# A change to a kernel

A Trainium2 kernel in raw Bass. Each change is traced through the code before it is run; then its result is given, and at the end why.

## The inputs

From the reference program:

~~~python
kernel_name = 'mk_perceiver_d2_seqx_r8_da69f1'
~~~

The reference program's inputs, by name, type and shape:

~~~text
x: float32 [2, 128, 128]
ctx_1024: float32 [2, 2048, 128]
mask_Bx1xSxS2_ff0: float32 [2, 1, 128, 2048]
L0_xattn_wq: float32 [128, 16, 8]
L0_xattn_wk: float32 [128, 16, 8]
L0_xattn_wv: float32 [128, 16, 8]
L0_xattn_wo: float32 [16, 8, 128]
L0_attn_W_dq: float32 [64, 128]
L0_attn_W_uq: float32 [128, 64]
L0_attn_W_dkv: float32 [64, 128]
L0_attn_W_uk: float32 [128, 64]
L0_attn_W_uv: float32 [128, 64]
L0_attn_W_o: float32 [128, 128]
L0_ffn_W: float32 [8, 128, 128]
L0_ffn_b: float32 [8, 128]
L0_ffn_logits: float32 [8]
L0_ffn_u: float32 [8]
L1_xattn_Wq: float32 [128, 128]
L1_xattn_Wk: float32 [128, 128]
L1_xattn_Wv: float32 [128, 128]
L1_xattn_Wo: float32 [128, 128]
L1_xattn_bo: float32 [128]
L1_attn_attn_w: float32 [384, 128]
L1_attn_attn_b: float32 [384]
L1_attn_out_w: float32 [128, 128]
L1_attn_out_b: float32 [128]
L1_ffn_router_weight: float32 [16, 128]
L1_ffn_e_bias: float32 [16]
L1_ffn_gate_w: float32 [16, 64, 128]
L1_ffn_up_w: float32 [16, 64, 128]
L1_ffn_down_w: float32 [16, 128, 64]
L1_ffn_sh_gate_w: float32 [128, 128]
L1_ffn_sh_up_w: float32 [128, 128]
L1_ffn_sh_down_w: float32 [128, 128]
~~~

## The kernel

This version passes the check below. Parts that the changes do not touch are left out, as marked.

~~~python
from contextlib import ExitStack
import numpy as np
import concourse.bass as bass
from concourse import mybir
F32 = mybir.dt.float32
BF16 = mybir.dt.bfloat16
U16 = mybir.dt.uint16
U32 = mybir.dt.uint32
I32 = mybir.dt.int32
ALU = mybir.AluOpType
ACT = mybir.ActivationFunctionType
AX = mybir.AxisListType
P = 128
B = 2
H = 16
HD = P // H
SK = 2048
# ... lines 18 to 20 left out
PARTS = 3
SLOTS = [(0, 0), (0, 1), (0, 2), (1, 0), (1, 1), (2, 0)]
K_TIMES = [sum(kp == part for kp, _ in SLOTS) for part in range(PARTS)]
K_LOADS = 2 * PARTS
HR = len(SLOTS) * HD
HOFF = 64
VW = HD + 1
VP = 32
# ... lines 29 to 31 left out
E = 16
FB = E * 64 // P
FB1 = FB + 1
GROUPS = 4
SCALE = float(HD) ** -0.5
BIG = 3.0e38
BIGHALF = 2.0e38
EPS = 1e-5
ROUTED_SCALE = 2.5
PK_A = dict(x=0, wk0=256, ident=384, wq0=512, wv0=640, wo0=768)
# ... lines 42 to 49 stand in the diff
PK_R_W = 544
# ... lines 51 to 58 stand in the diff
        sems = {}
        def S(name):
            if name not in sems:
                sems[name] = ctx.enter_context(nc.semaphore(name))
            return sems[name]
        bank = ctx.enter_context(nc.psum_tensor("bank", [P, 8, 512], F32))
        kscr = nc.dram_tensor("k_scratch", (2, B, PARTS, H, HD, SK), BF16, kind="Internal").ap()
        wA = sb("wA", [P, PK_A_W])
        wB = sb("wB", [P, PK_B_W])
        wC = sb("wC", [64, PK_C_W])
        wR = sb("wR", [1, PK_R_W])
        wM = sb("wM", [P, PK_M_W])
        ctxT_s = sb("ctxT_s", [P, B * SK])
        mask_s = sb("mask_s", [P, B, SK])
# ... lines 73 to 78 stand in the diff
        kpair = [sb(f"kpair{i}", [P, SK], BF16) for i in range(U)]
        q_rows = sb("q_rows", [P, NP, B * P], BF16)
        q_rest = sb("q_rest", [P, B * P])
        q_parts = sb("q_parts", [P, PARTS, B * P], BF16)
# ... lines 83 to 88 left out
        o_rec = sb("o_rec", [P, B, H])
# ... lines 90 to 100 left out
        xnT = sb("xnT", [P, B * P])
        dead_v = v_all[0][:, :, :, :, :].rearrange("p b k h w -> p (b k h w)")
        kexp = dead_v[:, 0:B * 4 * P].rearrange("p (b j k) -> p b j k", b=B, j=4)
# ... lines 104 to 112 stand in the diff
        w_g = sb("w_g", [P, P])
        w_gT = sb("w_gT", [P, P])
# ... lines 115 to 120 left out
        wsel = sb("wsel", [P, P])
        bsel = sb("bsel", [P, P])
# ... lines 123 to 129 stand in the diff
        r_six = sb("r_six", [P, B * GROUPS, 6])
        r_gs = sb("r_gs", [P, B, 8])
# ... lines 132 to 141 left out
        comb_parts = sb("comb_parts", [P, B, PARTS, E], BF16)
        combT = sb("combT", [PARTS * E, B * P], BF16)
# ... lines 144 to 150 stand in the diff
            return wB[:, PK_B[k]:PK_B[k] + w]
        def C_(k):
# ... lines 153 to 155 left out
        ident = A_("ident")
        ones_row = R_("ones")
        sel_o = B_("sel_o", 18)
        WK = [A_("wk0"), B_("wk1")]
        WV = [A_("wv0"), B_("wv1")]
        WQ = [A_("wq0"), B_("wq1")]
        WO = [A_("wo0"), B_("wo1")]
        def heads_ps(b):
            return bank[:, 7 - b, 256:256 + H * 9].rearrange("p (h c) -> p h c", c=9)
# ... lines 165 to 172 left out
        def _(sp):
            sp.dma_start(wA[:, 0:PK_A1_W], packA[:, 0:PK_A1_W]).then_inc(S("in_A"), 16)
            sp.dma_start(ctxT_s[:, 0:1024], ctxT[:, 0:1024]).then_inc(S("in_ctx0"), 16)
            sp.dma_start(wA[:, PK_A1_W:PK_A_W], packA[:, PK_A1_W:PK_A_W]).then_inc(S("in_A2"), 16)
            sp.dma_start(ctxT_s[:, 1024:2048], ctxT[:, 1024:2048]).then_inc(S("in_ctx1"), 16)
            sp.dma_start(selq[:, :].bitcast(U16), selq_d).then_inc(S("in_selq"), 16)
            for b in range(B):
                sp.dma_start(mask_s[:, b, :], mask[b, 0, :, :]).then_inc(S(f"in_mask{b}"), 16)
# ... lines 181 to 183 left out
            def store_k(l, b, half):
                sp.wait_ge(S("k_low"), 8 * l + 4 * b + 2 * half + 2)
# ... lines 186 to 189 left out
            def load_k(l, p, b, u):
                for a in range(2):
                    row = a * HOFF
                    for kp in range(PARTS):
# ... lines 194 to 196 left out
                        sp.dma_start(kpair[u][row:row + times * HD, :], src).then_inc(S(f"k_loaded{u}"), 16)
                        row += times * HD
            def cross_k(l, n):
                if n % NP == 0:
                    sp.wait_ge(S(f"k_stored{n // NP}"), 16 * 2 * PARTS * (l + 1))
                if l or n >= U:
                    sp.wait_ge(S("b_done"), 8 * (NN * l + n - U + 1))
                elif n == 0:
                    sp.wait_ge(S("k_ones"), U)
# ... lines 206 to 210 left out
            sp.dma_start(wB[:, :], packB).then_inc(S("in_B"), 16)
# ... lines 212 to 216 left out
            sp.dma_start(biases[:, :, :].rearrange("p k d -> p (k d)"),
                         packR[0:1, PK_R["bo1"]:PK_R["bo1"] + 3 * P].to_broadcast([P, 3 * P])).then_inc(S("in_bias"), 16)
            sp.dma_start(wC[:, :], packC).then_inc(S("in_C"), 16)
            for n in range(8, NN):
# ... lines 221 to 226 stand in the diff
            sp.dma_start(bsel[:, :], ffnb[bass.ds(idx, 1), :].to_broadcast([P, P])).then_inc(S("in_sel"), 16)
            for half in range(2):
# ... lines 229 to 236 left out
            sp.wait_ge(S("y_ready"), 2)
            sp.dma_start(out.rearrange("b t d -> t b d"), x).then_inc(S("out_done"), 16)
            sp.wait_ge(S("out_done"), 16)
# ... lines 240 to 245 stand in the diff
            def norm(ph):
                pool.wait_ge(S(f"{ph}_var"), 1)
                pool.tensor_tensor(y0[:, :], ve[:, :], mhalf[:, :], ALU.pow).then_inc(S(f"{ph}_y0"), 1)
            def prep_k(l, c):
                pool.wait_ge(S("k_mid"), 4 * l + c + 1)
                cols = slice(c * 512, (c + 1) * 512)
                pool.tensor_tensor(kparts[:, 2, cols], k_rest[c][:, :], kparts[:, 1, cols], ALU.subtract) \
                    .then_inc(S("k_low"), 1)
            def split_k(l, i):
                cols = slice((4 + i) * 512, (5 + i) * 512)
                done = 3 * (4 * l + i)
                pool.wait_ge(S("k_staged"), 4 * l + i + 1)
                pool.wait_ge(S("k_low"), 8 * l + 4 + i)
                if l and i == 0:
                    pool.wait_ge(S("k_stored1"), 16 * 2 * PARTS)
                pool.tensor_copy(kparts[:, 0, cols], s_sb[:, i, :]).then_inc(S("k_pool"), 1)
                pool.wait_ge(S("k_pool"), done + 1)
                pool.tensor_tensor(k_rest[i][:, :], s_sb[:, i, :], kparts[:, 0, cols], ALU.subtract) \
                    .then_inc(S("k_pool"), 1)
                pool.wait_ge(S("k_pool"), done + 2)
                pool.tensor_copy(kparts[:, 1, cols], k_rest[i][:, :]).then_inc(S("k_pool"), 1)
                pool.wait_ge(S("k_pool"), done + 3)
                pool.tensor_tensor(kparts[:, 2, cols], k_rest[i][:, :], kparts[:, 1, cols], ALU.subtract) \
                    .then_inc(S("k_low"), 1)
            def cross(l):
                g0 = NN * l
                for n in range(NN):
# ... lines 273 to 278 left out
                    pool.wait_ge(S("m_high"), g + 1)
                    pool.tensor_tensor(m3[:, :, HR + 1], negm[n % 2][:, :], m3[:, :, HR], ALU.subtract) \
# ... lines 281 to 304 stand in the diff
            pool.tensor_copy(ident_b[:, :], ident).then_inc(S("idents"), 1)
            for c in range(4):
# ... lines 307 to 311 left out
            pool.wait_ge(S("pv_done"), 4 * NN)
            pool.memset(v32, 0.0).then_inc(S("v32_zero"), 1)
# ... lines 314 to 325 stand in the diff
                pool.wait_ge(S("f_weight"), f // 2 + 1)
                pool.tensor_tensor(f_h[:, f, :], f_h[:, f, :], f_c[:, f, :], ALU.mult).then_inc(S("f_scaled"), 1)
        @block.scalar
        def _(act):
            act.dma_start(wR[:, :], packR).then_inc(S("in_R"), 16)
            chain = [0]
            def link(ins):
                chain[0] += 1
                ins.then_inc(S("act_link"), 1)
                act.wait_ge(S("act_link"), chain[0])
            def copy(dst, src, scale=1.0):
                return act.activation(dst, src, ACT.Copy, scale=scale)
            def prep_k(l, c):
                act.wait_ge(S("k_proj"), 4 * l + c + 1)
                if l and c == 0:
                    act.wait_ge(S("k_stored0"), 16 * 2 * PARTS)
                copy(kparts[:, 0, c * 512:(c + 1) * 512], bank[:, k_bank(l, c), :]).then_inc(S("k_high"), 1)
            def stage_k(l, i):
                act.wait_ge(S("k_ramp"), 4 * l + i + 1)
                copy(s_sb[:, i, :], bank[:, RAMP_BANK[i], :]).then_inc(S("k_staged"), 1)
            def prep_v(l, c):
                act.wait_ge(S("v_proj"), 4 * l + c + 1)
                copy(v_all[l][:, 0, c * 4:c * 4 + 4, :, 0:HD],
                     bank[:, v_bank(l, c), :].rearrange("p (k h d) -> p k h d", k=4, h=H)).then_inc(S("v_copied"), 1)
            def side_v(l, i):
                act.wait_ge(S("v_side"), 8 * l + i + 1)
                copy(v_all[l][:, 1, 2 * i:2 * i + 2, :, 0:HD],
                     bank[:, 6, 256:512].rearrange("p (k h d) -> p k h d", k=2, h=H)).then_inc(S("v_sided"), 1)
            def norm(ph):
                act.wait_ge(S(f"{ph}_xnTp"), 1)
                copy(xnT[:, :], bank[:, 0, 0:256]).then_inc(S(f"{ph}_xnT"), 1)
            def query(l):
                act.wait_ge(S("q_proj"), l + 1)
                copy(q_parts[:, 0, :], bank[:, 1, 0:256], SCALE).then_inc(S("q_high"), 1)
            def cross(l):
# ... lines 361 to 365 left out
                def put_qe(n):
                    act.wait_ge(S("qe_rows"), g0 + n + 1)
                    copy(q_exp[n % 2][:, :], bank[:, 6, 0:P]).then_inc(S("qe_put"), 1)
                def take_o(n):
                    act.wait_ge(S("pv_done"), 4 * (g0 + n + 1))
                    copy(o_sb[n % 2][:, :], bank[:, 7, 0:P]).then_inc(S("o_taken"), 1)
                def exp_unit(n, j):
# ... lines 373 to 375 left out
                    act.activation(probs[:, j % 4, :], bank[:, 4 + j % 2, :], ACT.Exp).then_inc(S("exp_done"), 1)
# ... lines 377 to 392 left out
                            prep_k(1, k1_after[n, j])
                take_o(NN - 1)
# ... lines 395 to 429 stand in the diff
            act.wait_ge(S("in_R"), 16)
            link(act.activation(gum[:, 0:8], R_("u", 8), ACT.Ln))
            act.activation(gum[:, 8:16], gum[:, 0:8], ACT.Ln, scale=-1.0).then_inc(S("gum_ln"), 1)
            act.wait_ge(S("gum_shift"), 1)
            act.activation(gum[:, 24:32], gum[:, 16:24], ACT.Exp).then_inc(S("gum_exp"), 1)
# ... lines 435 to 441 left out
            for c in range(4):
                prep_v(0, c)
            act.wait_ge(S("gum_lse"), 1)
            act.activation(gum[:, 62:63], gum[:, 33:34], ACT.Exp, scale=-1.0)
            act.wait_ge(S("in_mask1"), 16)
            act.activation(s_sb[:, 0:4, :].rearrange("p w n -> p (w n)"), mask_s[:, 1, :], ACT.Abs,
                           accum_out=flag_f[:, 1:2]).then_inc(S("mask1_sum"), 1)
# ... lines 449 to 463 left out
            act.activation(r_e[:, :, :], bank[:, 1, 0:2 * E].rearrange("p (b e) -> p b e", b=B),
                           ACT.Exp, scale=-1.0).then_inc(S("r_exp"), 1)
            def tanh(f):
                act.wait_ge(S("f_done"), f + 1)
                act.activation(f_t[:, f, :], bank[:, 3 + f % 4, 0:256], ACT.Tanh, scale=0.5) \
# ... lines 469 to 472 left out
            copy(combT[:, :], bank[0:PARTS * E, 2, 0:256]).then_inc(S("combT"), 1)
            for f in range(4, FB1):
                tanh(f)
                if f - 4 < FB // 2:
                    act.wait_ge(S("rep_done"), f - 3)
                    copy(f_c[:, 2 * f - 8:2 * f - 6, :], bank[:, r_bank(f - 4), :].rearrange("p (i t) -> p i t", i=2)) \
                        .then_inc(S("f_weight"), 1)
        @block.vector
        def _(dve):
            chain = [0]
            def link(ins):
                chain[0] += 1
                ins.then_inc(S("dve_link"), 1)
                dve.wait_ge(S("dve_link"), chain[0])
            V = nc.vector
# ... lines 488 to 494 stand in the diff
            dve.wait_ge(S("set_up"), 1)
            def fold(step):
# ... lines 497 to 506 left out
            def norm(ph, before=None, after=None):
# ... lines 508 to 513 left out
                V.tensor_scalar(ve[:, :], mv[:, :, 1], EPS, None, ALU.add).then_inc(S(f"{ph}_var"), 1)
# ... lines 515 to 520 left out
                for b in range(B):
                    V.tensor_scalar(xn[:, b, :], x[:, b, :], mv[:, b, 0:1], rstd[:, b:b + 1],
                                    ALU.subtract, ALU.mult).then_inc(S(f"{ph}_xn"), 1)
# ... lines 524 to 540 left out
            def cross(l):
# ... lines 542 to 550 left out
                def negate(n):
# ... lines 552 to 554 left out
                    V.tensor_reduce(negm[n % 2][:, :], mx[n % 2][:, :, :].rearrange("p w a -> p a w"), AX.X, ALU.max,
                                    negate=True).then_inc(S("neg_done"), 1)
                def divide():
                    dve.wait_ge(S("o_heads"), g0 + NN)
                    for b in range(B):
                        V.reciprocal(o_rec[:, b, :], heads_ps(b)[:, :, HD]).then_inc(S("o_rec"), 1)
# ... lines 561 to 569 left out
                for w in range(2):
                    maxima(1, w)
                    if w == 0:
                        negate(0)
                for n in range(NN):
# ... lines 575 to 580 left out
                    if n + 1 < NN:
                        negate(n + 1)
# ... lines 583 to 590 left out
                for b in range(B):
                    dve.wait_ge(S("o_out"), 2 * l + b + 1)
# ... lines 593 to 638 stand in the diff
                else:
                    dve.wait_ge(S("att_out"), 1)
                    link(V.tensor_tensor(x[:, :, :], bank[:, 4, 0:256].rearrange("p (b d) -> p b d", b=B), x[:, :, :],
                                         ALU.add))
            dve.wait_ge(S("in_R"), 16)
            link(V.tensor_reduce(gum[:, 34:35], R_("logits", 8), AX.X, ALU.max))
            V.tensor_scalar(gum[:, 16:24], R_("logits", 8), gum[:, 34:35], None, ALU.subtract) \
                .then_inc(S("gum_shift"), 1)
            def gum_sum():
                dve.wait_ge(S("gum_exp"), 1)
                V.tensor_reduce(gum[:, 32:33], gum[:, 24:32], AX.X, ALU.add).then_inc(S("gum_sum"), 1)
# ... lines 650 to 655 left out
            link(V.tensor_scalar(gum[:, 36:44], gum[:, 16:24], gum[:, 33:34], None, ALU.subtract))
            dve.wait_ge(S("in_mask0"), 16)
            V.tensor_scalar(s_sb[:, 4:8, :].rearrange("p w n -> p (w n)"), mask_s[:, 0, :], 0.0, None, ALU.not_equal,
                            ALU.add, accum_out=flag_f[:, 0:1])
            dve.wait_ge(S("mask1_sum"), 1)
            V.tensor_scalar(flag_f[:, 2:3], flag_f[:, 1:2], 0.0, None, ALU.not_equal).then_inc(S("flag_rows"), 1)
            dve.wait_ge(S("gum_ln"), 1)
            link(V.tensor_tensor(gum[:, 44:52], gum[:, 36:44], gum[:, 8:16], ALU.subtract))
            dve.wait_ge(S("flag_sum"), 1)
# ... lines 665 to 668 left out
            def add_bias(bias, ready):
                ready()
                link(V.tensor_tensor(x[:, :, :], x[:, :, :], bias.unsqueeze(1).to_broadcast([P, B, P]), ALU.add))
# ... lines 672 to 681 left out
            link(V.tensor_tensor(x[:, :, :], bank[:, 1, 0:256].rearrange("p (b d) -> p b d", b=B), x[:, :, :], ALU.add))
            norm("n3")
# ... lines 684 to 689 stand in the diff
            dve.wait_ge(S("r_exp"), 1)
            link(V.tensor_scalar(r_e[:, :, :], r_e[:, :, :], 1.0, None, ALU.add))
            link(V.reciprocal(r_sc[:, :, :], r_e[:, :, :]))
            link(V.tensor_tensor(r_scb[:, :, :], r_sc[:, :, :],
                                 bank[:, 1, 64:64 + E].unsqueeze(1).to_broadcast([P, B, E]), ALU.add))
            g4 = r_scb[:, :, :].rearrange("p b (g k) -> p (b g) k", k=4)
            V.tensor_tensor(r_six[:, :, 0:3], g4[:, :, 0:3], g4[:, :, 1:4], ALU.add)
            V.tensor_tensor(r_six[:, :, 3:5], g4[:, :, 0:2], g4[:, :, 2:4], ALU.add)
            link(V.tensor_tensor(r_six[:, :, 5:6], g4[:, :, 0:1], g4[:, :, 3:4], ALU.add))
            link(V.tensor_reduce(r_gs[:, :, 0:4], r_six[:, :, :].rearrange("p (b g) s -> p b g s", b=B), AX.X, ALU.max))
# ... lines 700 to 703 left out
            for b in range(B):
                last = V.match_replace(r_mr[:, b, :], r_top[:, b, :], r_gs[:, b, :], BIG)
            link(last)
            link(V.tensor_scalar(r_gm[:, :, :], r_mr[:, :, :], BIGHALF, None, ALU.is_ge))
            link(V.tensor_tensor(r_msk[:, :, :].rearrange("p b (g k) -> p b g k", k=4),
                                 r_scb[:, :, :].rearrange("p b (g k) -> p b g k", k=4),
                                 r_gm[:, :, 0:4].unsqueeze(3).to_broadcast([P, B, GROUPS, 4]), ALU.mult))
# ... lines 711 to 731 left out
            for f in range(FB1 + 1):
                if f < FB1:
# ... lines 734 to 736 left out
                    V.scalar_tensor_tensor(f_a[:, f % 2, :], f_t[:, f, :], 1.0, bank[:, 3 + f % 4, 0:256],
                                           ALU.add, ALU.mult).then_inc(S("f_silu"), 1)
# ... lines 739 to 743 left out
            for b in range(B):
                dve.wait_ge(S("down_done"), 1)
                V.tensor_tensor(x[:, b, :], bank[:, b, 0:P], x[:, b, :], ALU.add).then_inc(S("y_ready"), 1)
        @block.tensor
        def _(pe):
            T = nc.tensor
            def mm(out_, lhsT, rhs, start=True, stop=True, **kw):
                return T.matmul(out_, lhsT=lhsT, rhs=rhs, start=start, stop=stop, **kw)
            def prep_k(l, c):
                if l == 0:
                    pe.wait_ge(S(f"in_ctx{c // 2}"), 16)
                mm(bank[:, k_bank(l, c), :], WK[l], ctxT_s[:, c * 512:(c + 1) * 512]).then_inc(S("k_proj"), 1)
            def ramp_k(l, i):
# ... lines 757 to 760 left out
                mm(bank[:, RAMP_BANK[i], :], WK[l], ctxT_s[:, (4 + i) * 512:(5 + i) * 512]).then_inc(S("k_ramp"), 1)
            def v_tile(out_, l, t):
                return mm(out_, ctxT_s[:, t * P:(t + 1) * P], WV[l])
            def prep_v(l, c):
                if c >= 2:
                    pe.wait_ge(S("v_copied"), 4 * l + c - 1)
                for i in range(4):
                    last = v_tile(bank[:, v_bank(l, c), i * P:(i + 1) * P], l, 4 * c + i)
                last.then_inc(S("v_proj"), 1)
# ... lines 770 to 781 left out
            def query(l):
                mm(bank[:, 1, 0:256], WQ[l], xnT[:, :]).then_inc(S("q_proj"), 1)
# ... lines 784 to 792 left out
            def cross(l, masked):
# ... lines 794 to 806 left out
                def a_head(n, w, a):
                    rows, keys = slice(a * HOFF, (a + 1) * HOFF), slice(w * 512, (w + 1) * 512)
# ... lines 809 to 814 left out
                def b_unit(n, j):
                    k, a = j // 2, j % 2
                    rows = slice(a * HOFF, (a + 1) * HOFF)
# ... lines 818 to 886 left out
            def cross_out(l):
# ... lines 888 to 894 left out
                if l == 0:
# ... lines 896 to 898 left out
                    mm(bank[:, 4, P:2 * P], C_("w_uqT"), C_("w_dq"))
                    mm(bank[0:64, 4, 2 * P:3 * P], B_("w_uv", 64), B_("w_oT")).then_inc(S("fold1"), 1)
                pe.wait_ge(S("oT"), l + 1)
                for b in range(B):
                    last = mm(bank[:, 1 + b, 0:P], oT[:, b * P:(b + 1) * P], WO[l])
                    last.then_inc(S("o_out"), 1)
                if l == 0:
                    pe.wait_ge(S("fold1_c"), 1)
                    mm(bank[:, 5, 0:P], C_("w_dkv"), v_eff[:, :])
                    mm(bank[0:64, 5, P:2 * P], B_("w_uk", 64), w_gT[:, :]).then_inc(S("fold2"), 1)
            def self_attention(l):
                wq, wk, wv = (B_("aq"), B_("ak"), B_("av")) if l else (w_g[:, :], wk_eff[:, :], wv_eff[:, :])
                mm(bank[:, 1, 0:256], wq, xnT[:, :]).then_inc(S("q_self"), 1)
                if l == 0:
                    pe.wait_ge(S("fold3_c"), 1)
                mm(bank[:, 2, 0:256], wk, xnT[:, :]).then_inc(S("k_self"), 1)
                if l == 0:
                    pe.wait_ge(S("k_rest1"), 4 + 4)
                for b in range(B):
                    last = mm(bank[:, 3, b * P:(b + 1) * P], xnT[:, b * P:(b + 1) * P], wv)
# ... lines 919 to 964 stand in the diff
                    for b in range(B):
                        last = T.transpose(bank[:, 3, b * P:(b + 1) * P], att[:, b, :], ident)
                    last.then_inc(S("attT_p"), 1)
                    pe.wait_ge(S("attT"), 1)
                    for b in range(B):
                        last = mm(bank[:, 4, b * P:(b + 1) * P], attT[:, b * P:(b + 1) * P], B_("aoT"))
# ... lines 971 to 979 left out
            for c in range(4):
                prep_v(0, c)
            pe.wait_ge(S("q_split"), 1)
            pe.wait_ge(S("k_rest1"), 4)
# ... lines 984 to 991 stand in the diff
            pe.wait_ge(S("idents"), 1)
            entries = pe.value_load(flag_i[0:1, 0:1], min_val=0, max_val=P * B * SK)
# ... lines 994 to 998 left out
            for c in range(2):
                prep_v(1, c)
            pe.wait_ge(S("fold2_c"), 1)
# ... lines 1002 to 1010 stand in the diff
                last = mm(bank[:, 1, b * P:(b + 1) * P], xnT[:, b * P:(b + 1) * P], wsel[:, :])
            last.then_inc(S("ff_out"), 1)
# ... lines 1013 to 1022 left out
            for b in range(B):
                mm(bank[:, 1, b * E:(b + 1) * E], xnT[:, b * P:(b + 1) * P], B_("router", E))
            mm(bank[:, 1, 64:64 + E], ones_row, R_("ebias", E)).then_inc(S("r_logits"), 1)
# ... lines 1026 to 1065 left out
def constants():
    one = np.uint16(0x3F80)
    selq = np.zeros((P, 2, PARTS, P), np.uint16)
    for h in range(H):
        for s, (_, qp) in enumerate(SLOTS):
            for d in range(HD):
                selq[h * HD + d, h // 2 % 2, qp, (h % 2) * HOFF + s * HD + d] = one
    sel_o = np.zeros((P, 2, 9), np.float32)
    for t in range(4):
        for c in range(VW):
            sel_o[t * 32 + c, t // 2, c] = 1.0
    hsel = np.zeros((P, 4), np.float32)
    qsel = np.zeros((P, 4), np.float32)
    for h in range(H):
        hsel[h * HD:(h + 1) * HD, h % 4] = 1.0
        qsel[h * HD:(h + 1) * HD, h // 4] = SCALE
    rep = np.zeros((PARTS, E, FB * P), np.uint16)
# ... lines 1083 to 1094 stand in the diff
                            f["L0_xattn_wv"].reshape(P, P), f["L0_xattn_wo"].reshape(P, P)], axis=1)
    aw = f["L1_attn_attn_w"].reshape(H, 3, HD, P)
    ab = f["L1_attn_attn_b"].reshape(H, 3, HD)
    aq, ak, av = (aw[:, i].reshape(P, P).T for i in range(3))
    bq, bk, bv = (ab[:, i].reshape(P) for i in range(3))
# ... lines 1100 to 1106 stand in the diff
    down = np.concatenate([f["L1_ffn_down_w"].transpose(0, 2, 1).reshape(E * 64, P), f["L1_ffn_sh_down_w"].T], axis=0)
    packM = np.concatenate([f["L1_ffn_gate_w"].reshape(E * 64, P).T, f["L1_ffn_sh_gate_w"].T,
                            f["L1_ffn_up_w"].reshape(E * 64, P).T, f["L1_ffn_sh_up_w"].T,
# ... lines 1110 to 1116 stand in the diff
        a = np.ascontiguousarray(a)
        arrays["in_" + name] = a
        args.append(nc.dram_tensor("in_" + name, a.shape, mybir.dt.from_np(a.dtype), kind="ExternalInput").ap())
    out = nc.dram_tensor("out_0", (B, P, P), F32, kind="ExternalOutput").ap()
    perceiver_kernel(nc, *args, out)
    r = run_bass_kernel_spmd(nc, [arrays], core_ids=[0])
    return r.results[0]["out_0"]
~~~

## The check

Each version is built for the chip and then run in the instruction-level simulator with its race detector on. The run must end, and the outputs must be finite and agree with the reference within bounds. A version can fail by a data race, a semaphore race, a deadlock, NaN or inf, wrong values, a read of memory that it has not written, or a refusal by the build. The simulator fills memory that was never written with NaN and refuses most reads of bytes that still belong to an earlier tile.

## Change 1, to the kernel above

~~~diff
--- before.py
+++ after.py
@@ -42,8 +42,9 @@
 PK_A1_W = 512
 PK_A_W = 896
 PK_B = dict(wk1=0, wv1=128, wq1=256, wo1=384, w_oT=512, w_uv=640, w_uk=704, aq=768, ak=896, av=1024,
-            aoT=1152, router=1280, hsel=1296, qsel=1300, sel_o=1304, bq=1322, bk=1323)
-PK_B_W = 1324
+            aoT=1152, router=1280, hsel=1296, qsel=1300, sel_o=1304, bq=1322, bk=1323,
+            rsel=1324, fill=1328, nfill=1329, upper=1330)
+PK_B_W = 1458
 PK_C = dict(w_dq=0, w_uqT=128, w_dkv=256)
 PK_C_W = 384
 PK_R = dict(u=0, logits=8, bo1=16, bv=144, bout=272, ebias=400, ones=416)
@@ -51,8 +52,12 @@
 PK_M = dict(gate=0, up=1152, down=2304)
 PK_M_W = 3456
 K1_BANK = (0, 1, 2, 3)
-SUB_POOL = (0, 1, 3, 5)
-def perceiver_kernel(nc, packA, packB, packC, packR, packM, ffnW, ffnb, mask, ctxT, selq_d, rep_d, out):
+A_BANK = (4, 5, 6, 7)
+T_BANK = ((0, 1, 2, 3), (4, 1, 2, 3))
+NEG_BANK = (4, 5)
+PV_BANK = (0, 6)
+BACK_BANK = (7, 5)
+def perceiver_kernel(nc, packA, packB, packC, packR, packM, ffnW, ffnb, mask, ctxT, selq_d, rep_d, cm_d, out):
     with ExitStack() as ctx:
         def sb(name, shape, dt=F32):
             return ctx.enter_context(nc.sbuf_tensor(name, shape, dt))
@@ -73,6 +78,7 @@
         selq = sb("selq", [P, 2 * PARTS * P], BF16)
         rep = sb("rep", [PARTS * E, FB * P], BF16)
         ident_b = sb("ident_b", [P, P], BF16)
+        cm = sb("cm", [P, 2, P], BF16)
         kparts = sb("kparts", [P, PARTS, B * SK], BF16)
         k_rest = [sb(f"k_rest{i}", [P, 512]) for i in range(4)]
         v_all = [sb(f"v_all{l}", [P, B, KB, H, VW]) for l in range(2)]
@@ -104,9 +110,16 @@
         qexp = dead_v[:, B * 4 * P + B * H * VP:2 * B * 4 * P + B * H * VP].rearrange("p (b g q) -> p b g q", b=B, g=4)
         v32 = dead_v[:, B * 4 * P:B * 4 * P + B * H * VP].rearrange("p (b h w) -> p b h w", b=B, h=H)
         s_sb = sb("s_sb", [P, 2 * 4, 512])
-        pT = mask_s[:, :, :].rearrange("p b (w n) -> p (b w) n", n=512)
+        wide = mask_s[:, :, :].rearrange("p b (w n) -> p (b w) n", n=512)
         o_flat = sb("o_flat", [P, B, 512])
-        s_mx = sb("s_mx", [P, 8, 4])
+        q_s = sb("q_s", [P, B, P])
+        k_s = sb("k_s", [P, B, P])
+        bq_s = sb("bq_s", [P, 1])
+        s_neg = sb("s_neg", [P, B, P])
+        s_row = sb("s_row", [P, B, 4, P])
+        suf = sb("suf", [P, B, H, VW])
+        e_fill = sb("e_fill", [P, B, H])
+        o_fill = sb("o_fill", [P, B, H, VW])
         s_rec = sb("s_rec", [P, B, H])
         att = sb("att", [P, B, P])
         attT = sb("attT", [P, B * P])
@@ -123,7 +136,8 @@
         biases = sb("biases", [P, 3, P])
         flag_f = sb("flag_f", [P, 3])
         flag_i = sb("flag_i", [1, 1], I32)
-        ones_col = sb("ones_col", [P, 1])
+        ones_sq = sb("ones_sq", [P, P])
+        ones_col = ones_sq[:, 0:1]
         r_e = sb("r_e", [P, B, E])
         r_sc = sb("r_sc", [P, B, E])
         r_scb = sb("r_scb", [P, B, E])
@@ -144,7 +158,7 @@
         f_t = s_sb[:, :, :].rearrange("p w n -> p (w n)")[:, 0:FB1 * 256].rearrange("p (f t) -> p f t", t=256)
         f_h = dead_v[:, 0:FB1 * 256].rearrange("p (f t) -> p f t", t=256)
         f_a = kpair[0][:, :].bitcast(F32)[:, 0:512].rearrange("p (i t) -> p i t", i=2)
-        f_c = pT[:, 0:4, :].rearrange("p w (i t) -> p (w i) t", t=256)
+        f_c = wide[:, 0:4, :].rearrange("p w (i t) -> p (w i) t", t=256)
         def A_(k, w=P):
             return wA[:, PK_A[k]:PK_A[k] + w]
         def B_(k, w=P):
@@ -221,6 +235,7 @@
                 cross_k(0, n)
             sp.dma_start(wM[:, :], packM).then_inc(S("in_M"), 16)
             sp.dma_start(rep[:, :].bitcast(U16), rep_d).then_inc(S("in_M"), 16)
+            sp.dma_start(cm[:, :, :].rearrange("p t k -> p (t k)").bitcast(U16), cm_d).then_inc(S("in_cm"), 16)
             sp.wait_ge(S("idx"), 1)
             idx = sp.value_load(gidx[0:1, 0:1], min_val=0, max_val=7)
             sp.dma_start(wsel[:, :], ffnW[bass.ds(idx, 1), :, :]).then_inc(S("in_sel"), 16)
@@ -240,6 +255,7 @@
         @block.gpsimd
         def _(pool):
             pool.memset(mhalf[:, :], -0.5).then_inc(S("mhalf"), 1)
+            pool.memset(s_neg[:, :, :], 0.0).then_inc(S("neg_zero"), 1)
             two_ones = float(np.array([0x3F80, 0x3F80], np.uint16).view(np.float32)[0])
             for i in range(U):
                 pool.memset(kpair[i][:, :].bitcast(F32), two_ones).then_inc(S("k_ones"), 1)
@@ -281,24 +297,12 @@
                         .then_inc(S("m_rows"), 1)
                     if n < 4:
                         split_k(l, n)
-            def causal(l):
-                for w in range(8):
-                    pool.wait_ge(S("s_copied"), 8 * l + w + 1)
-                    v = s_sb[:, w, :].rearrange("p (h k) -> p h k", h=4)
-                    pool.affine_select(out=v, in_=v, compare_op=ALU.is_ge, fill=(-BIG if l == 0 else -10000.0),
-                                       base=0, pattern=[[0, 4], [-1, P]], channel_multiplier=1) \
-                        .then_inc(S("s_masked"), 1)
-                    if l and w == 2:
-                        pool.wait_ge(S("v32"), 2)
-                        pool.wait_ge(S("in_bias"), 16)
-                        v = v32[:, :, :, 0:HD]
-                        bias = biases[:, 1, :].rearrange("p (h d) -> p h d", h=H).unsqueeze(1)
-                        pool.tensor_tensor(v, v, bias.to_broadcast([P, B, H, HD]), ALU.add).then_inc(S("v_biased"), 1)
-                    if w - 1 in SUB_POOL:
-                        pool.wait_ge(S("s_max"), 8 * l + w)
-                        v = s_sb[:, w - 1, :].rearrange("p (h k) -> p h k", h=4)
-                        pool.tensor_tensor(v, v, s_mx[:, w - 1, :].unsqueeze(2).to_broadcast([P, 4, P]),
-                                           ALU.subtract).then_inc(S("s_sub_pool"), 1)
+            def bias_v():
+                pool.wait_ge(S("v32"), 2)
+                pool.wait_ge(S("in_bias"), 16)
+                v = v32[:, :, :, 0:HD]
+                bias = biases[:, 1, :].rearrange("p (h d) -> p h d", h=H).unsqueeze(1)
+                pool.tensor_tensor(v, v, bias.to_broadcast([P, B, H, HD]), ALU.add).then_inc(S("v_biased"), 1)
             pool.wait_ge(S("mhalf"), 1)
             norm("n0")
             pool.wait_ge(S("in_A"), 16)
@@ -314,12 +318,11 @@
             pool.wait_ge(S("v32_zero"), 1)
             pool.memset(v32[:, :, :, HD:HD + 1], 1.0).then_inc(S("v32_ones"), 1)
             norm("n1")
-            causal(0)
             norm("n2")
             norm("n3")
             cross(1)
             norm("n4")
-            causal(1)
+            bias_v()
             norm("n5")
             for f in range(FB):
                 pool.wait_ge(S("f_inner"), f + 1)
@@ -395,35 +398,47 @@
                 act.wait_ge(S("oT_p"), l + 1)
                 copy(oT[:, :], bank[:, 0, 0:256]).then_inc(S("oT"), 1)
             def self_attention(l):
-                def s_copy(w):
-                    act.wait_ge(S("s_done"), 8 * l + w + 1)
-                    copy(s_sb[:, w, :], bank[:, 4 + w % 4, :]).then_inc(S("s_copied"), 1)
-                def s_exp(w):
-                    done = sum(k in SUB_POOL for k in range(w + 1))
-                    if w in SUB_POOL:
-                        act.wait_ge(S("s_sub_pool"), len(SUB_POOL) * l + done)
-                    else:
-                        act.wait_ge(S("s_sub"), (8 - len(SUB_POOL)) * l + w + 1 - done)
-                    act.activation(s_sb[:, w, :], s_sb[:, w, :], ACT.Exp).then_inc(S("s_exp"), 1)
-                def p_copy(w):
-                    act.wait_ge(S("p_trans"), 8 * l + w + 1)
-                    copy(pT[:, w, :], bank[:, w % 2, :]).then_inc(S("p_copied1"), 1)
-                for w in range(8 + 8):
-                    if w < 8:
-                        s_copy(w)
-                    if w == 1:
-                        act.wait_ge(S("v_self"), l + 1)
-                        act.wait_ge(S("v32_ones"), 1)
-                        copy(v32[:, :, :, 0:HD], bank[:, 3, 0:256].rearrange("p (b h d) -> p b h d", b=B, d=HD)) \
-                            .then_inc(S("v32"), 1)
-                    if 3 <= w < 11:
-                        s_exp(w - 3)
-                    if 5 <= w < 13 and (w - 5) % 2:
-                        p_copy(w - 5)
-                    if w in (10, 13):
-                        b = (w - 5) // 8
-                        act.wait_ge(S("pv_self"), 8 * l + 4 * b + 4)
-                        copy(o_flat[:, b, :], bank[:, 2 + b, :]).then_inc(S("o_flat"), 1)
+                wide_q = bank[:, 1, 0:256].rearrange("p (b q) -> p b q", b=B)
+                wide_k = bank[:, 2, 0:256].rearrange("p (b k) -> p b k", b=B)
+                act.wait_ge(S("q_self"), l + 1)
+                if l:
+                    act.wait_ge(S("bq_s"), 1)
+                    act.activation(q_s[:, :, :], wide_q, ACT.Identity, bias=bq_s[:, :], scale=SCALE).then_inc(S("q_s"), 1)
+                    act.wait_ge(S("k_self"), l + 1)
+                    act.activation(k_s[:, :, :], wide_k, ACT.Identity, bias=B_("bk", 1)).then_inc(S("k_s"), 1)
+                else:
+                    copy(q_s[:, :, :], wide_q, SCALE).then_inc(S("q_s"), 1)
+                    act.wait_ge(S("k_self"), l + 1)
+                    copy(k_s[:, :, :], wide_k).then_inc(S("k_s"), 1)
+                act.wait_ge(S("v_self"), l + 1)
+                act.wait_ge(S("v32_ones"), 1)
+                copy(v32[:, :, :, 0:HD], bank[:, 3, 0:256].rearrange("p (b h d) -> p b h d", b=B, d=HD)) \
+                    .then_inc(S("v32"), 1)
+                if l:
+                    act.wait_ge(S("suf_done"), 1)
+                    copy(suf[:, :, :, :], bank[:, 0, 0:B * H * VW].rearrange("p (b h c) -> p b h c", b=B, c=VW)) \
+                        .then_inc(S("suf"), 1)
+                def exp_fill(b):
+                    act.wait_ge(S("s_neg"), 2 * l + b + 1)
+                    act.activation(e_fill[:, b, :].rearrange("p (g j) -> p g j", g=4),
+                                   s_neg[:, b, :].rearrange("p (g r) -> p g r", g=4)[:, :, 0:4], ACT.Exp,
+                                   bias=B_("fill", 1)).then_inc(S("e_fill"), 1)
+                def exp_group(b, g):
+                    act.wait_ge(S("st_done"), 8 * l + 4 * b + g + 1)
+                    act.activation(s_sb[:, 4 * b + g, :], bank[:, T_BANK[b][g], :], ACT.Exp).then_inc(S("s_exp"), 1)
+                def flat(b):
+                    act.wait_ge(S("pv_self"), 8 * l + 4 * b + 4)
+                    copy(o_flat[:, b, :], bank[:, PV_BANK[b], :]).then_inc(S("o_flat"), 1)
+                if l:
+                    exp_fill(0)
+                for g in range(4):
+                    exp_group(0, g)
+                flat(0)
+                if l:
+                    exp_fill(1)
+                for g in range(4):
+                    exp_group(1, g)
+                flat(1)
                 if l:
                     act.wait_ge(S("attT_p"), 1)
                     copy(attT[:, :], bank[:, 3, 0:256]).then_inc(S("attT"), 1)
@@ -488,7 +503,7 @@
             for i in range(2):
                 V.memset(m_rows[i][:, :], 0.0).then_inc(S("m_zero"), 1)
                 V.memset(v_all[i][:, :, :, :, HD:VW], 1.0).then_inc(S("v_zero"), 1)
-            V.memset(ones_col[:, :], 1.0)
+            V.memset(ones_sq[:, :], 1.0)
             V.memset(r_gs[:, :, :], -BIG)
             V.memset(r_top[:, :, :], BIG)
             V.memset(r_top4[:, :, :], BIG).then_inc(S("set_up"), 1)
@@ -593,46 +608,64 @@
                     last = V.tensor_tensor(x[:, b, :], bank[:, 1 + b, 0:P], x[:, b, :], ALU.add)
                 link(last)
             def self_attention(l, within=None):
-                bk, bq = (B_("bk", 1), B_("bq", 1)) if l else (0.0, 0.0)
-                for b in range(B):
-                    dve.wait_ge(S("q_self"), l + 1)
-                    q = bank[:, 1, b * P:(b + 1) * P].unsqueeze(1).to_broadcast([P, 4, P])
-                    V.scalar_tensor_tensor(qexp[:, b, :, :], q, bq,
-                                           B_("qsel", 4).unsqueeze(2).to_broadcast([P, 4, P]), ALU.add, ALU.mult) \
-                        .then_inc(S("qexp"), 1)
+                bk = B_("bk", 1) if l else 0.0
+                heads4 = B_("hsel", 4).unsqueeze(2).to_broadcast([P, 4, P])
+                def expand_k(b):
                     dve.wait_ge(S("k_self"), l + 1)
                     k = bank[:, 2, b * P:(b + 1) * P].unsqueeze(1).to_broadcast([P, 4, P])
-                    V.scalar_tensor_tensor(kexp[:, b, :, :], k, bk,
-                                           B_("hsel", 4).unsqueeze(2).to_broadcast([P, 4, P]), ALU.add, ALU.mult) \
-                        .then_inc(S("kexp"), 1)
-                def s_max(w):
-                    dve.wait_ge(S("s_masked"), 8 * l + w + 1)
-                    V.tensor_reduce(s_mx[:, w, :], s_sb[:, w, :].rearrange("p (h k) -> p h k", h=4), AX.X, ALU.max) \
-                        .then_inc(S("s_max"), 1)
-                def s_sub(w):
-                    dve.wait_ge(S("s_max"), 8 * l + w + 1)
-                    v = s_sb[:, w, :].rearrange("p (h k) -> p h k", h=4)
-                    V.tensor_tensor(v, v, s_mx[:, w, :].unsqueeze(2).to_broadcast([P, 4, P]), ALU.subtract) \
-                        .then_inc(S("s_sub"), 1)
-                def p_copy(w):
-                    dve.wait_ge(S("p_trans"), 8 * l + w + 1)
-                    V.tensor_copy(pT[:, w, :], bank[:, w % 2, :]).then_inc(S("p_copied0"), 1)
-                for w in range(8 + 4):
-                    if w < 8:
-                        s_max(w)
-                        if w not in SUB_POOL:
-                            s_sub(w)
-                    if w >= 4 and (w - 4) % 2 == 0:
-                        p_copy(w - 4)
-                if within:
-                    within()
-                for b in range(B):
+                    V.scalar_tensor_tensor(kexp[:, b, :, :], k, bk, heads4, ALU.add, ALU.mult).then_inc(S("kexp"), 1)
+                def expand_q(b):
+                    dve.wait_ge(S("q_s"), l + 1)
+                    V.tensor_tensor(qexp[:, b, :, :], q_s[:, b, :].unsqueeze(1).to_broadcast([P, 4, P]), heads4,
+                                    ALU.mult).then_inc(S("qexp"), 1)
+                def s_max(b):
+                    dve.wait_ge(S("sa_done"), 2 * l + b + 1)
+                    neg = s_neg[:, b, :].rearrange("p (g r) -> p g r", g=4)[:, :, 0:4]
+                    if l == 0 and b == 0:
+                        dve.wait_ge(S("neg_zero"), 1)
+                    for i in range(2):
+                        last = V.tensor_reduce(neg[:, 2 * i:2 * i + 2, :],
+                                               bank[:, 4 + 2 * i:6 + 2 * i, :].rearrange("p g (j k) -> p g j k", j=4),
+                                               AX.X, ALU.max, negate=True)
+                    if l:
+                        link(last)
+                        last = V.tensor_scalar(neg, neg, B_("nfill", 1), None, ALU.min)
+                    last.then_inc(S("s_neg"), 1)
+                def rows(b):
+                    dve.wait_ge(S("neg_t"), 2 * l + b + 1)
+                    if l:
+                        dve.wait_ge(S("st_done"), 4 * b + 4)
+                    V.tensor_tensor(s_row[:, b, :, :],
+                                    bank[:, NEG_BANK[b], 0:P].unsqueeze(1).to_broadcast([P, 4, P]),
+                                    B_("rsel", 4).unsqueeze(2).to_broadcast([P, 4, P]), ALU.mult) \
+                        .then_inc(S("s_row"), 1)
+                def finish(b):
+                    if l:
+                        dve.wait_ge(S("suf"), 1)
+                        dve.wait_ge(S("e_fill"), b + 1)
+                        link(V.tensor_tensor(o_fill[:, b, :, :], suf[:, b, :, :],
+                                             e_fill[:, b, :].unsqueeze(2).to_broadcast([P, H, VW]), ALU.mult))
                     dve.wait_ge(S("o_back"), 2 * l + b + 1)
-                    o = bank[:, 5 + b, :].rearrange("p (h w) -> p h w", w=VP)
+                    o = bank[:, BACK_BANK[b], :].rearrange("p (h w) -> p h w", w=VP)
+                    if l:
+                        link(V.tensor_tensor(o_fill[:, b, :, :], o_fill[:, b, :, :], o[:, :, 0:VW], ALU.add))
+                        o = o_fill[:, b, :, :]
                     link(V.reciprocal(s_rec[:, b, :], o[:, :, HD]))
                     V.tensor_tensor(att[:, b, :].rearrange("p (h d) -> p h d", h=H), o[:, :, 0:HD],
                                     s_rec[:, b, :].unsqueeze(2).to_broadcast([P, H, HD]), ALU.mult) \
                         .then_inc(S("att"), 1)
+                expand_k(0)
+                expand_q(0)
+                expand_k(1)
+                s_max(0)
+                expand_q(1)
+                rows(0)
+                s_max(1)
+                rows(1)
+                if within:
+                    within()
+                for b in range(B):
+                    finish(b)
                 dve.wait_ge(S("att"), 2 * l + 2)
                 if l == 0:
                     link(V.tensor_tensor(x[:, :, :], att[:, :, :], x[:, :, :], ALU.add))
@@ -684,6 +717,7 @@
             query(1)
             add_bias(biases[:, 0, :], lambda: dve.wait_ge(S("in_bias"), 16))
             cross(1)
+            V.tensor_scalar(bq_s[:, :], B_("bq", 1), SCALE, None, ALU.mult).then_inc(S("bq_s"), 1)
             norm("n4")
             self_attention(1, lambda: add_bias(biases[:, 2, :], lambda: None))
             norm("n5")
@@ -919,46 +953,85 @@
                 last.then_inc(S("v_self"), 1)
                 if l == 0:
                     pe.wait_ge(S("v_copied"), 6)
-                def scores(w):
-                    b, g = w // 4, w % 4
+                    pe.wait_ge(S("in_cm"), 16)
+                def group(g):
+                    return slice(32 * g, 32 * g + 32)
+                def mask(o, t):
+                    mm(o, ident_b[:, :], cm[:, t, :].unsqueeze(1).to_broadcast([P, 4, P]), stop=False)
+                def scores(b):
+                    for g in range(4):
+                        if b and g == 0:
+                            pe.wait_ge(S("s_row"), 2 * l + 1)
+                        mask(bank[:, A_BANK[g], :].rearrange("p (j k) -> p j k", j=4), 0)
+                    pe.wait_ge(S("q_s"), l + 1)
+                    pe.wait_ge(S("kexp"), 2 * l + b + 1)
+                    for g in range(4):
+                        last = mm(bank[:, A_BANK[g], :], q_s[group(g), b, :],
+                                  kexp[group(g), b, :, :].rearrange("p j k -> p (j k)"), start=False)
+                    last.then_inc(S("sa_done"), 1)
+                def turned(b):
+                    if b == 0:
+                        pe.wait_ge(S("kexp"), 2 * l + 2)
+                        pe.wait_ge(S("v32"), l + 1)
+                        if l:
+                            pe.wait_ge(S("suf"), 1)
+                    else:
+                        pe.wait_ge(S("s_neg"), 2 * l + 2)
+                        pe.wait_ge(S("s_exp"), 8 * l + 4)
+                    pe.wait_ge(S("k_s"), l + 1)
+                    for g in range(4):
+                        mask(bank[:, T_BANK[b][g], :].rearrange("p (j k) -> p j k", j=4), 1)
                     pe.wait_ge(S("qexp"), 2 * l + b + 1)
-                    pe.wait_ge(S("kexp"), 2 * l + b + 1)
-                    if w >= 4:
-                        pe.wait_ge(S("s_copied"), 8 * l + w - 3)
-                    mm(bank[:, 4 + w % 4, :], qexp[:, b, g, :],
-                       kexp[:, b, :, :].rearrange("p j k -> p (j k)")).then_inc(S("s_done"), 1)
-                def transposes(w):
-                    pe.wait_ge(S("s_exp"), 8 * l + w + 1)
-                    if w >= 2:
-                        pe.wait_ge(S(f"p_copied{w % 2}"), 4 * l + w // 2)
-                    for h in range(4):
-                        last = T.transpose(bank[:, w % 2, h * P:(h + 1) * P], s_sb[:, w, h * P:(h + 1) * P], ident)
-                    last.then_inc(S("p_trans"), 1)
-                def values(w):
-                    b, g = w // 4, w % 4
-                    pe.wait_ge(S(f"p_copied{w % 2}"), 4 * l + w // 2 + 1)
+                    for g in range(4):
+                        mm(bank[:, T_BANK[b][g], :], k_s[group(g), b, :],
+                           qexp[group(g), b, :, :].rearrange("p j q -> p (j q)"), start=False, stop=False)
+                def neg_rows(b):
+                    pe.wait_ge(S("s_neg"), 2 * l + b + 1)
+                    T.transpose(bank[:, NEG_BANK[b], 0:P], s_neg[:, b, :], ident).then_inc(S("neg_t"), 1)
+                def subtract(b):
+                    pe.wait_ge(S("s_row"), 2 * l + b + 1)
+                    for g in range(4):
+                        mm(bank[:, T_BANK[b][g], :], ones_sq[group(g), :],
+                           s_row[group(g), b, :, :].rearrange("p j q -> p (j q)"), start=False) \
+                            .then_inc(S("st_done"), 1)
+                def values(b, g):
+                    if g == 0 and b == 0:
+                        pe.wait_ge(S("v_biased"), 1) if l else pe.wait_ge(S("v32"), 1)
+                    pe.wait_ge(S("s_exp"), 8 * l + 4 * b + g + 1)
                     for t in range(4):
-                        last = mm(bank[t * 32:(t + 1) * 32, 2 + b, g * P:(g + 1) * P], v32[:, b, 4 * g + t, :],
-                                  pT[:, w, t * P:(t + 1) * P])
+                        last = mm(bank[t * 32:(t + 1) * 32, PV_BANK[b], g * P:(g + 1) * P], v32[:, b, 4 * g + t, :],
+                                  s_sb[:, 4 * b + g, t * P:(t + 1) * P])
                     last.then_inc(S("pv_self"), 1)
                 def back(b):
                     pe.wait_ge(S("o_flat"), 2 * l + b + 1)
+                    if b == 0:
+                        pe.wait_ge(S("s_neg"), 2 * l + 2)
+                    else:
+                        pe.wait_ge(S("s_row"), 2 * l + 2)
                     for g in range(4):
-                        last = T.transpose(bank[:, 5 + b, g * P:(g + 1) * P], o_flat[:, b, g * P:(g + 1) * P], ident)
+                        last = T.transpose(bank[:, BACK_BANK[b], g * P:(g + 1) * P], o_flat[:, b, g * P:(g + 1) * P], ident)
                     last.then_inc(S("o_back"), 1)
-                for w in range(8 + 6):
-                    if w == 0:
-                        for u in range(1):
-                            scores(u)
-                    if w + 1 < 8:
-                        scores(w + 1)
-                    if 4 <= w < 12:
-                        transposes(w - 4)
-                    if w >= 6:
-                        if w == 6:
-                            pe.wait_ge(S("v_biased"), 1) if l else pe.wait_ge(S("v32"), 1)
-                        values(w - 6)
+                scores(0)
+                if l:
+                    pe.wait_ge(S("v_biased"), 1)
+                    for b in range(B):
+                        last = mm(bank[:, 0, b * H * VW:(b + 1) * H * VW].rearrange("p (h c) -> p h c", c=VW),
+                                  B_("upper"), v32[:, b, :, 0:VW])
+                    last.then_inc(S("suf_done"), 1)
+                turned(0)
+                neg_rows(0)
+                scores(1)
+                subtract(0)
+                values(0, 0)
+                values(0, 1)
+                values(0, 2)
+                neg_rows(1)
+                turned(1)
+                values(0, 3)
+                subtract(1)
                 back(0)
+                for g in range(4):
+                    values(1, g)
                 back(1)
                 if l:
                     pe.wait_ge(S("att"), 4)
@@ -984,8 +1057,8 @@
             pe.wait_ge(S("in_selq"), 16)
             place_q()
             pe.wait_ge(S("flag_rows"), 1)
-            mm(bank[0:1, 7, 0:1], flag_f[:, 0:1], ones_col[:, :], stop=False)
-            mm(bank[0:1, 7, 0:1], flag_f[:, 2:3], ones_col[:, :], start=False).then_inc(S("flag_sum"), 1)
+            mm(bank[0:1, 7, 0:1], flag_f[:, 0:1], ones_col, stop=False)
+            mm(bank[0:1, 7, 0:1], flag_f[:, 2:3], ones_col, start=False).then_inc(S("flag_sum"), 1)
             pe.wait_ge(S("flag"), 1)
             pe.wait_ge(S("m_zero"), 2)
             pe.wait_ge(S("v_copied"), 4)
@@ -1002,9 +1075,9 @@
             mm(bank[:, 4, 0:P], C_("w_dkv"), k_effT[:, :]).then_inc(S("fold3"), 1)
             norm("n1")
             self_attention(0)
-            prep_v(1, 2)
             pe.wait_ge(S("att"), 2)
-            prep_v(1, 3)
+            for c in range(2, 4):
+                prep_v(1, c)
             norm("n2")
             pe.wait_ge(S("in_sel"), 32)
             for b in range(B):
@@ -1083,12 +1156,21 @@
     for e in range(E):
         rep[:, e, e * 64:(e + 1) * 64] = one
     rep = rep.reshape(PARTS * E, FB * P)
-    return selq.reshape(P, 2 * PARTS * P), sel_o.reshape(P, 18), hsel, qsel, rep
+    rsel = np.zeros((P, 4), np.float32)
+    for g in range(4):
+        for j in range(4):
+            rsel[32 * g + j, j] = 1.0
+    fill = np.full((P, 1), -10000.0, np.float32)
+    fill[P - 1] = -BIG
+    later = np.arange(P)[:, None] < np.arange(P)[None, :]
+    low = np.uint16(np.float32(-BIG).view(np.uint32) >> 16)
+    cm = np.stack([np.where(later, low, np.uint16(0)), np.where(later.T, low, np.uint16(0))], axis=1).astype(np.uint16)
+    return cm.reshape(P, 2 * P), rsel, fill, later.T.astype(np.float32), selq.reshape(P, 2 * PARTS * P), sel_o.reshape(P, 18), hsel, qsel, rep
 def kernel(**inp):
     import concourse.bacc as bacc
     from concourse.bass_utils import run_bass_kernel_spmd
     f = {k: np.ascontiguousarray(v) for k, v in inp.items()}
-    selq, sel_o, hsel, qsel, rep = constants()
+    cm, rsel, fill, upper, selq, sel_o, hsel, qsel, rep = constants()
     x = f["x"]
     ident = np.eye(P, dtype=np.float32)
     packA = np.concatenate([x[0], x[1], f["L0_xattn_wk"].reshape(P, P), ident, f["L0_xattn_wq"].reshape(P, P),
@@ -1100,7 +1182,7 @@
     packB = np.concatenate([f["L1_xattn_Wk"].T, f["L1_xattn_Wv"].T, f["L1_xattn_Wq"].T, f["L1_xattn_Wo"].T,
                             f["L0_attn_W_o"].T, f["L0_attn_W_uv"], f["L0_attn_W_uk"], aq, ak, av,
                             f["L1_attn_out_w"].T, f["L1_ffn_router_weight"].T, hsel, qsel, sel_o,
-                            bq[:, None], bk[:, None]], axis=1)
+                            bq[:, None], bk[:, None], rsel, fill, -fill, upper], axis=1)
     packC = np.concatenate([f["L0_attn_W_dq"], f["L0_attn_W_uq"].T, f["L0_attn_W_dkv"]], axis=1)
     packR = np.concatenate([f["L0_ffn_u"], f["L0_ffn_logits"], f["L1_xattn_bo"], bv, f["L1_attn_out_b"],
                             f["L1_ffn_e_bias"], np.ones(P, np.float32)])[None, :]
@@ -1110,7 +1192,7 @@
                             down.reshape(FB1, P, P).transpose(1, 0, 2).reshape(P, FB1 * P)], axis=1)
     ctxT = f["ctx_1024"].reshape(B * SK, P).T
     ins = dict(packA=packA, packB=packB, packC=packC, packR=packR, packM=packM, ffnW=f["L0_ffn_W"], ffnb=f["L0_ffn_b"],
-               mask=f["mask_Bx1xSxS2_ff0"], ctxT=ctxT, selq_d=selq, rep_d=rep)
+               mask=f["mask_Bx1xSxS2_ff0"], ctxT=ctxT, selq_d=selq, rep_d=rep, cm_d=cm)
     nc = bacc.Bacc("TRN2", target_bir_lowering=False, num_devices=1)
     arrays, args = {}, []
     for name, a in ins.items():
~~~

### Trace

1. The diff in order.
- packB widens from 1324 to 1458 columns: rsel, fill, nfill, upper.
- New bank tables: A (4,5,6,7), T ((0,1,2,3),(4,1,2,3)), NEG (4,5), PV (0,6), BACK (7,5). There is a new operand `cm_d`.
- New SBUF: cm, q_s, k_s, bq_s, s_neg, s_row, suf, e_fill, o_fill, ones_sq. `s_mx` goes and pT is renamed `wide`.
- SP loads cm under `in_cm`. Pool zeroes s_neg, and causal() is replaced by `bias_v`.
- ACT writes q_s, k_s, v32 and suf, then runs exp_fill, exp_group and flat.
- DVE runs expand, s_max, rows and finish, and forms bq_s.
- PE runs scores, turned, neg_rows, subtract, values and back. prep_v(1,2) moves behind `att`.
- Constants and inputs follow.

2. Host data. rsel is 1324 to 1327, fill 1328, nfill 1329, upper 1330 to 1457, in concatenation order. `constants()` returns cm, rsel, fill, upper first, and the caller unpacks that order. `cm_d` is last in `ins` and last before `out`. This closes.

3. Mask values. The out of `mask(o, 0)` is cm[q,0,k], low where q<k. For t=1 it is cm[k,1,q], low where q<k. `low` is the top half of -3e38, a finite bf16. Adding an ordinary score and -max stays finite, and Exp gives 0. Zero identity entries times low give zero, so no NaN arises.

4. Score algebra. hsel marks h%4, and rows 32g to 32g+31 hold heads 4g to 4g+3. With K=32 the score is q_s against kexp, giving [q,(j,k)]; the turned form is k_s against qexp. s_neg column 32g+j holds -max. The transpose puts it on partition 32g+j, rsel spreads it to column j, and ones_sq over group g sums the 32 rows to one value. The other rows are zero, because Pool memset s_neg and DVE waits `neg_zero`. Bases 0, 32, 64 and 96 are legal row positions.

5. Does accumulation survive? Each bank sees the mask with start=True, then only start=False until complete. The mask covers all 128 partitions and 512 columns, so all written bits are set. In values(), later start=True writes clear bits of finished columns only, and the data stays. suf's two matmuls use disjoint columns 0:144 and 144:288 the same way.

6. Layer 1 fill. A masked key has score -10000. neg = min(-max, 10000) except in row 127, where nfill is 3e38. e_fill = exp(neg+fill), and fill -3e38 gives 0 for row 127. `upper`[p,q]=1 for q<p, so suf[q] sums later keys with the ones column, after `v_biased`. The numerator and denominator both receive it in finish(). bq_s is bq*SCALE and Identity uses scale=SCALE, so (q+bq)*SCALE holds. The values are right.

7. PE order with l=0. scores(0) masks banks 4 to 7 before any q_s wait. Could an earlier reader still hold them? Bank 4's fold is covered by `fold3_c`, bank 5's by `fold2_c`, heads in 6 and 7 by the chain through `oT`; earlier V banks by `v_copied` 6. In l=1 the n4 chain through x and xnT follows the cross reads.

8. turned(0) writes banks 0 to 3. Bank 1 was read by ACT (`q_s`), bank 2 by DVE (`kexp` 2l+2) and ACT (`k_s`), bank 3 by ACT (`v32`), bank 0 in l=1 by ACT (`suf`). All are waited for before the masks.

9. neg_rows(0) overwrites bank 4 after `s_neg` 2l+1. scores(1) waits `s_row` 2l+1, so rows(0) has read bank 4; banks 5 to 7 are covered by the same s_neg. neg_rows(1) writes bank 5 after s_neg 2l+2. turned(1) takes 4,1,2,3 after s_neg 2l+2 and `s_exp` 8l+4.

10. values(0,0) writes bank 0 after s_exp 8l+1, when ACT has left bank 0. values(1,g) writes bank 6 after s_max(1). back(0) writes 7 after s_neg 2l+2; back(1) writes 5 after `s_row` 2l+2. finish reads them after `o_back`.

11. Does rows() with `st_done` 4b+4 in l=1 block? Eight increments came from l=0, so 4 and 8 are already met, and l=0's reads of s_row are over. It cannot deadlock.

12. Waiting cycle, l=1. DVE runs expand_k(0), expand_q(0), expand_k(1), then s_max(0) on `sa_done` 3. PE needs `v_biased`, Pool needs v32=2, ACT gives v32 before waiting `suf_done`, and PE gives suf_done before waiting `suf`. turned(0) needs qexp 3, already issued. rows(0) needs neg_t 3, which comes before scores(1). flat(0) needs pv_self 12, which values(0,3) supplies before subtract(1), while exp_group(1,*) needs st_done from subtract(1). back(0) waits flat(0), which is ahead of those on ACT. No cycle.

13. Same-engine hazards on DVE: neg is written by two reduces; `link(last)` comes before the min. o_fill has a link after each step. s_row leaves by semaphore. s_sb WAR: ACT overwrites PE-read slots in l=1 only after later PE semaphores. v32 in l=1 waits `v_self` 2, behind l=0's values on the in-order PE.

14. The moved prep_v(1,2) now follows `att` 2, so banks 0, 5, 6 and 7 have all been read. v_bank is left out; that wait only adds order. `v_copied` 5 and 6 for c=2,3 are unchanged. ACT's matching lines are left out.

15. Bank 2: ACT's k_s copy and DVE's expand_k both wait only `k_self`, so two engines read one bank with no order between them. The Trainium skill's PSUM page says that read against read on one bank and quadrant collides on silicon. No bytes are written, so as a data race it has no writer. Whether the detector counts two reads is not shown; this is the open risk.

16. Space. The growth is 536+512+1024+1024+4+1024+4096+1152+128+1152+508-128, about 11 KB per partition. U and several tensors are left out, so the total cannot be formed. The printed large ones already take most of 208 KiB, so some risk remains.

17. Operands. rows() and finish() take one PSUM input each. Pool touches only SBUF. The masks use bf16 for both operands with a 512-column output in one bank. bq_s and the bias columns are [P,1]. All are legal.

18. Weighing. No wrong value, cycle or overwritten unread byte was found. The riskiest new access is the reuse of bank 4 for scores, negated rows and the turned scores; `pe.wait_ge(S("s_row"), 2 * l + 1)` and the s_neg 2l+2 wait close it. The shared read of bank 2 and unseen space are the residue. The forecast is a pass.

Verdict before the run: it passes the check (chance of passing: 73 in 100).

### Result

The version failed with a data race.

~~~text
PsumBankConflict: PSUM bank conflict (core 0): Activation READ(bank) and the earlier DVE READ(bank) both use PSUM bank 2, partitions 0-31, and nothing orders them: the earlier instruction is DVE instruction #154 and engine Activation is only synchronized with DVE instructions through #151.
Prior Instruction I-1939 : DVE TensorScalarPtr wait:S[k_self]>=1 out=[dt.float32@v_all0_set+512:[[4608, 128], [1, 512]]] in=[dt.float32@bank_set+1152:[[4096, 128], [0, 4], [1, 128]], 0, dt.float32@wB_set+1296:[[1458, 128], [1, 4], [0, 128]]] op0=AluOpType.add reverse0=False op1=AluOpType.mult reverse1=False apply_transpose=False is_tensor_scalar_addr=False is_scalar_tensor_tensor=True is_tensor_tensor_scan=False negate_second_output=False  update:S[kexp]++1
Current Instruction I-1114 : ACT Activation wait:S[k_self]>=1 out=[dt.float32@k_s_set:[[256, 128], [1, 256]]] in=[dt.float32@bank_set+1024:[[4096, 128], [1, 256]], 0, 1, 0] func=ActivationFunctionType.Copy  update:S[k_s]++1
~~~

## Trying a fix

Step 15 found this fault. DVE #154 is `expand_k` with `kexp`, reading bank 2 at offset 1152; the Activation read at 1024 is the `k_s` copy. Both wait only for `k_self`, and DVE #151 precedes #154. A `k_s` wait before the expansions orders both layers and both batches.

~~~diff
--- before.py
+++ after.py
@@ -613,4 +613,5 @@
                 def expand_k(b):
                     dve.wait_ge(S("k_self"), l + 1)
+                    dve.wait_ge(S("k_s"), l + 1)
                     k = bank[:, 2, b * P:(b + 1) * P].unsqueeze(1).to_broadcast([P, 4, P])
                     V.scalar_tensor_tensor(kexp[:, b, :, :], k, bk, heads4, ALU.add, ALU.mult).then_inc(S("kexp"), 1)
~~~

Every expansion now follows the Activation read of bank 2, in both layers. No cycle arises: `k_s` needs only `q_self`, `k_self` and, in layer 1, `bq_s`, which DVE issues before the norm. The semaphore rises once per layer, so `l + 1` is exact. The other printed bank handovers have waits. What remains is a second conflict or race in partly unseen code that the first stop hid; a pass is more likely than not. Chance of passing: 77 in 100.

The patched version passed the check.

The run confirms that one `k_s` wait in `expand_k` is enough for this check; no second fault showed, and the patched version was not run on a chip. The patch cures the fault. It also holds `expand_k(0)` behind ACT's q copy of bank 1, an order that the conflict on bank 2 does not call for. A wait of ACT for `kexp` at `2 * l + 2` before its k copy would also order the reads; no run tested it.

## Why change 1 failed

The rule that decides the case is in the Trainium skill's PSUM page: two different engines may not access one bank and quadrant at the same time, reads against reads included. Before the change only DVE read the k projection in bank 2, because ACT made no `k_s`; within `self_attention` ACT read the bank only later, for `o_flat`. By that page a chip would be harmed whenever the reads overlap: status 1004 and wrong read data.

The trace in hindsight. Step 15 found the exact pair, then talked it down: "No bytes are written, so as a data race it has no writer", and "Whether the detector counts two reads is not shown". Step 18 then called it residue and named the reuse of bank 4 as the riskiest new access instead. The check's wording names no bank conflict, but the page cited in step 15 says that read against read collides, and nothing ordered the two reads. The finding should have decided the verdict.

Step 8 came earlier to the same place. It listed both readers, "bank 2 by DVE (`kexp` 2l+2) and ACT (`k_s`)", but tested them only against PE's next write and never against each other. Writing out the waits would have shown it: both sides wait for `k_self`, `expand_k(1)` also follows `q_s`, and ACT's k copy waits for neither of DVE's bank 2 reads. The patched version adds the missing order, DVE after ACT.

To carry over. When a change gives a PSUM bank a second reader on another engine, look for a semaphore that orders the two reads against each other, not only each of them against the next write. Two unordered reads of one bank and quadrant by ScalarE and VectorE are a conflict.
